# A change to a kernel

A Trainium2 kernel in raw Bass. Each change is traced through the code before it is run; then its result is given, and at the end why.

## The inputs

The reference program's inputs, by name, type and shape:

~~~text
L0_attn_hidden_states: float32 [8, 256, 256]
L0_attn_Wq: float32 [192, 256]
L0_attn_Wk: float32 [192, 256]
L0_attn_Wv: float32 [384, 256]
L0_attn_Wb: float32 [6, 256]
L0_attn_Wa: float32 [6, 256]
L0_attn_A_log: float32 [6]
L0_attn_dt_bias: float32 [6]
L0_attn_conv_wq: float32 [192, 4]
L0_attn_conv_wk: float32 [192, 4]
L0_attn_conv_wv: float32 [384, 4]
L0_attn_Wg: float32 [384, 256]
L0_attn_norm_w: float32 [64]
L0_attn_Wo: float32 [256, 384]
L0_ffn_weight: float32 [256, 256]
L0_ffn_rram_variation: float32 [256, 256]
~~~

## The kernel

This version passes the check below. Parts that the changes do not touch are left out, as marked.

~~~python
from contextlib import ExitStack
import concourse.bass as bass
from concourse import mybir
ALU = mybir.AluOpType
ACT = mybir.ActivationFunctionType
AX = mybir.AxisListType
F32 = mybir.dt.float32
I32 = mybir.dt.int32
BF16 = mybir.dt.bfloat16
P = 128
B, T, HID = 8, 256, 256
H, DK, DV, TAPS = 6, 32, 64, 4
CH = 32
NC = T // CH
PAIRS = B // 2
G3 = 3
U = G3 * NC
TOK = 2 * T
TT = TOK // P
KT = HID // P
CONV_TILES, GATE_TILES = 6, 3
VTILE_LO, VTILE_HI, VTILE_B = 3, 4, 5
HALF = CH // 2
CONV_DEPTH = 4
SLOT = [(j + CONV_DEPTH - 1) % CONV_DEPTH for j in range(CONV_TILES)]
UH = U // 2
EPS_K = 1e-6
EPS_O = 1e-5 * DK
EPS_LN = 1e-5
TH_X, TH_W, SC_W = 0.33, 0.2, 0.6
RSQRT_MAGIC = 0x5F3759DF
C_QUARTER, C_REP, C_TRI, C_STRICT, C_ONES, C_IDENT = 0, 4, 132, 260, 388, 516
# ... lines 33 to 35 left out
        self.eng, self.sem, self.n = eng, sem, 0
    def counted(self, instruction):
        self.n += 1
        instruction.then_inc(self.sem, 1)
        return self.n
    def until(self, n):
        self.eng.wait_ge(self.sem, n)
    def __call__(self, instruction):
        self.until(self.counted(instruction))
def program(nc, x, x_t, w_proj, w_conv, w_ab, a_log, dt_bias, norm_w, w_out, w_ffn, w_rram, consts, out):
    ctx = ExitStack()
    with ctx:
        def sb(name, shape, dt=F32):
            return ctx.enter_context(nc.sbuf_tensor(name, shape, dt))
        def pb(name, shape, dt=F32):
            return ctx.enter_context(nc.psum_tensor(name, shape, dt))
        def sem(name):
            return ctx.enter_context(nc.semaphore(name))
        def view(flat, start, *sizes, dt=F32):
            n = 1
            for size in sizes:
                n *= size
            words = n if dt == F32 else n // 2
            v = flat[:, start:start + words]
            if dt != F32:
                v = v.bitcast(dt)
            names = "abcde"[:len(sizes)]
            return v.rearrange(f"p ({' '.join(names)}) -> p {' '.join(names)}",
                               **dict(zip(names[1:], sizes[1:])))
        cst = sb("cst", [P, C_END])
        xt = sb("xt", [P, KT, B * T])
# ... lines 67 to 73 left out
        wsplit = sb("wsplit", [P, 3, KT, HID], BF16)
# ... lines 75 to 142 left out
        (v_o, v_n), (r_o, r_n), (t_o, t_n) = ((t[:, 0:U], t[:, U:]) for t in (v_all, r_all, t_all))
        o_ch = view(conv_buf, 0, GATE_TILES, TOK)
        hid = view(hid_buf, 0, TT, HID)
        x1 = view(x1_buf, 0, TT, HID)
        res = x1
        pos = view(tok_buf, 0, TT, HID, dt=BF16)
        xq = view(tok_buf, TT * HID // 2, TT, HID, dt=BF16)
        xq_t = view(tok_buf, TT * HID, TT, KT, P, dt=BF16)
        stats = sb("stats", [P, TT, 6])
        mv = sb("mv", [P, TT, 2])
        y_out = hid
        UF = U // 2
        end_sq = raw[:, :, :, :].rearrange("p d b t -> p (d b t)")[:, 0:U * DV].rearrange(
            "p (g c v) -> p g c v", g=G3, c=NC)
        end_hid = v_tok[:, :, :, :, :].rearrange("p g c h v -> p (g c h v)")[:, 0:TT * HID].rearrange(
            "p (b s c) -> p b s c", b=2, s=2)
        end_x1 = kq[:, :, :, :].rearrange("p g k t -> p (g k t)")[:, 0:TT * HID].rearrange(
            "p (b s c) -> p b s c", b=2, s=2)
# ... lines 161 to 163 left out
        pj = pb("pj", [P, 2, 512])
        fr = pb("fr", [P, 3, 512])
        pc = pb("pc", [P, 512])
        po = pb("po", [P, 512])
        pg = pb("pg", [P, 512])
        y_bank = (pg, pj[:, 1, :])
        turn_bank = (fr[:, 2, :], pj[:, 0, :])
        ld_const, ld_conv, ld_x0, ld_x, ld_wproj, ld_wrest, ld_small, ld_wout, ld_res, hid_moved = (
            sem(n) for n in ("ld_const", "ld_conv", "ld_x0", "ld_x", "ld_wproj", "ld_wrest", "ld_small",
                             "ld_wout", "ld_res", "hid_moved"))
        zeroed, vec_own, act_own, ffn_ready = (sem(n) for n in ("zeroed", "vec_own", "act_own", "ffn_ready"))
        proj_done, tile_out, silu_done, kc_part, on_scaled = (
            sem(n) for n in ("proj_done", "tile_out", "silu_done", "kc_part", "on_scaled"))
# ... lines 177 to 186 left out
        x32_done, p_mm, p_done, merge_mm, tt_done, rv_done = (
            sem(n) for n in ("x32_done", "p_mm", "p_done", "merge_mm", "tt_done", "rv_done"))
        ks_mm, r_done, u_mm, u_done, s_mm, s_done, sdec_done, o_mm, o_out = (
            sem(n) for n in ("ks_mm", "r_done", "u_mm", "u_done", "s_mm", "s_done", "sdec_done", "o_mm",
                             "o_out"))
        gate_mm, gate_done = (sem(n) for n in ("gate_mm", "gate_done"))
        osq_done, on_done, og_done, y_mm, y_in, xq_done, xqt_mm, xqt_done, ffn_mm, ffn_in, out_done = (
            sem(n) for n in ("osq_done", "on_done", "og_done", "y_mm", "y_in", "xq_done", "xqt_mm",
                             "xqt_done", "ffn_mm", "ffn_in", "out_done"))
        end_x, end_squared, end_gated, end_y, end_ternary = (
            sem(n) for n in ("end_x", "end_squared", "end_gated", "end_y", "end_ternary"))
        end_turned, end_moved, end_ffn, end_out, end_stored = (
            sem(n) for n in ("end_turned", "end_moved", "end_ffn", "end_out", "end_stored"))
        N_SMALL = 4
        block = ctx.enter_context(nc.Block())
        def after(eng, semaphore, count, k, per_pair):
            eng.wait_ge(semaphore, k * per_pair + count)
# ... lines 204 to 215 left out
        def first(k):
            return k == 0
        def last(k):
            return k == PAIRS - 1
        @block.sync
        def _(sp):
# ... lines 222 to 225 left out
            sp.dma_start(nw[:, :], norm_w).then_inc(ld_small, 16)
            sp.dma_start(alog[:, :], a_log.to_broadcast([P, H])).then_inc(ld_small, 16)
            sp.dma_start(dtb[:, :], dt_bias.to_broadcast([P, H])).then_inc(ld_small, 16)
            sp.dma_start(xt[:, :, TOK:], x_t.rearrange("k p n -> p k n")[:, :, TOK:]).then_inc(ld_x, 16)
            sp.dma_start(wf[:, :, :], w_ffn.rearrange("k p n -> p k n")).then_inc(hid_moved, 16)
            sp.dma_start(wr[:, :, :], w_rram.rearrange("k p n -> p k n")).then_inc(hid_moved, 16)
            sp.dma_start(wout[:, :, :], w_out.rearrange("k p n -> p k n")).then_inc(ld_wout, 16)
            x_pairs = x.rearrange("(q b) t c -> q (b t) c", b=2)
            out_pairs = out.rearrange("(q b) t c -> q (b t) c", b=2)
            def load_residual(k):
                after(sp, on_scaled, 1, k, 1)
                sp.dma_start(res[:, :, :], x_pairs[k, :, :].rearrange(
                    "(n p) c -> p n c", p=P)).then_inc(ld_res, 16)
            def store(k):
                for n in range(2):
                    after(sp, out_done, n + 1, k, 2)
                    sp.dma_start(out_pairs[k, n * T:(n + 1) * T, :].rearrange(
                        "(n p) c -> p n c", p=P), y_out[:, 2 * n:2 * n + 2, :]).then_inc(hid_moved, 16)
            load_residual(0)
            for k in range(1, PAIRS - 1):
                load_residual(k)
                store(k - 1)
            sp.wait_ge(tt_done, 2 * PAIRS)
            sp.dma_start(end_x1.rearrange("p b s c -> p (b s) c"), x_pairs[PAIRS - 1, :, :].rearrange(
                "(n p) c -> p n c", p=P)).then_inc(end_x, 16)
            out_last = out_pairs[PAIRS - 1, :, :].rearrange("(b s p) c -> p b s c", b=2, s=2)
            store(PAIRS - 2)
            for s in range(2):
                sp.wait_ge(end_out, 2 * (s + 1))
                sp.dma_start(out_last[:, :, s, :], end_hid[:, :, s, :]).then_inc(end_stored, 16)
            sp.wait_ge(hid_moved, 16 * 2 * PAIRS)
            sp.wait_ge(end_stored, 32)
        @block.tensor
        def _(pe):
# ... lines 260 to 264 left out
            def project(k, j):
                if not first(k):
                    if j < 2:
                        after(pe, dexp_done, 0, k, 1)
                    if j == 1:
                        after(pe, y_in, 0, k - 1, 2)
                if not (first(k) and j < 2):
                    after(pe, tile_out, j - 1, k, CONV_TILES)
                for t in range(KT):
# ... lines 274 to 358 left out
                    mm = by_head(po[:, g * DV:(g + 1) * DV], a_t[:, k % 2, g * NC + c, :], u_sb[:, g, :],
                                 start=(c == 0 and g == 0), stop=True, skip_group_check=True)
                mm.then_inc(o_mm, 1)
            def project_out(k, part):
                if part == 0:
                    after(pe, og_done, GATE_TILES, k, GATE_TILES)
                for n in range(2 * part, 2 * part + 2):
                    for j in range(GATE_TILES):
                        mm = pe.matmul(y_bank[part][:, (n % 2) * HID:(n % 2 + 1) * HID],
                                       o_ch[:, j, n * P:(n + 1) * P], wout[:, j, :],
                                       start=(j == 0), stop=(j == GATE_TILES - 1))
                    if n % 2:
                        mm.then_inc(y_mm, 1)
            def feed_forward(k):
                after(pe, xq_done, 1, k, 1)
                after(pe, gate_done, GATE_TILES, k, GATE_TILES)
                for n in range(TT):
                    for t in range(KT):
                        mm = pe.transpose(pg[:, :].bitcast(BF16)[:, (n * KT + t) * P:(n * KT + t + 1) * P],
                                          xq[:, n, t * P:(t + 1) * P], identb[:, :])
                mm.then_inc(xqt_mm, 1)
            def feed_forward_products(k, part):
                if part == 0:
                    after(pe, xqt_done, 1, k, 1)
                    if not last(k):
                        after(pe, tt_done, 2, k + 1, 2)
                for n in range(2 * part, 2 * part + 2):
                    for t in range(KT):
                        for w in range(3):
                            mm = pe.matmul(fr[:, n // 2, (n % 2) * HID:(n % 2 + 1) * HID], xq_t[:, n, t, :],
                                           wsplit[:, w, t, :], start=(t == 0 and w == 0),
                                           stop=(t == KT - 1 and w == 2))
                    if n % 2:
                        mm.then_inc(ffn_mm, 1)
            def end_project_out(s):
                pe.wait_ge(end_gated, GATE_TILES * (s + 1))
                for b in range(2):
                    for j in range(GATE_TILES):
                        mm = pe.matmul(y_bank[s][:, b * HID:(b + 1) * HID],
                                       o_ch[:, j, b * T + s * P:b * T + (s + 1) * P], wout[:, j, :],
                                       start=(j == 0), stop=(j == GATE_TILES - 1))
                mm.then_inc(end_y, 1)
            def end_transposes(s):
                pe.wait_ge(end_ternary, s + 1)
                for b in range(2):
                    for t in range(KT):
                        mm = pe.transpose(turn_bank[s].bitcast(BF16)[:, (b * KT + t) * P:(b * KT + t + 1) * P],
                                          end_xq[:, b, s, t * P:(t + 1) * P], identb[:, :])
                mm.then_inc(end_turned, 1)
            def end_feed_forward(s):
                pe.wait_ge(end_moved, s + 1)
                for b in range(2):
                    for t in range(KT):
                        for w in range(3):
                            mm = pe.matmul(fr[:, s, b * HID:(b + 1) * HID],
                                           end_xq_t[:, s, (b * KT + t) * P:(b * KT + t + 1) * P],
                                           wsplit[:, w, t, :], start=(t == 0 and w == 0),
                                           stop=(t == KT - 1 and w == 2))
                mm.then_inc(end_ffn, 1)
            def turn(k, front, tail):
                if front and not first(k):
                    project(k + 1, 0)
# ... lines 421 to 500 left out
            turn(PAIRS - 1, False, True)
            end_project_out(0)
            end_project_out(1)
            end_transposes(0)
            end_feed_forward(0)
            end_transposes(1)
            end_feed_forward(1)
        @block.scalar
        def _(act):
            act.dma_start(wconv[:, :, :], w_conv.rearrange("j p m -> p j m")).then_inc(ld_conv, 16)
            act.dma_start(cst[:, :], consts).then_inc(ld_const, 16)
            def tile_out_of_psum(k, j):
                after(act, proj_done, j + 1, k, CONV_TILES)
                if not first(k) or j >= CONV_DEPTH:
                    after(act, silu_done, j + 1 - CONV_DEPTH if j >= CONV_DEPTH else 0, k, CONV_TILES)
                if not first(k) and j == 1:
                    after(act, y_mm, 0, k - 1, 2)
                bank = pj[:, j % 2, :].rearrange("p (b t) -> p b t", b=2)
                act.activation(raw[:, SLOT[j], :, TAPS - 1:], bank, ACT.Copy)
                act.activation(conv[:, SLOT[j], :, :], bank, ACT.Identity,
                               scale=wconv[:, j, TAPS - 1:TAPS]).then_inc(tile_out, 1)
            def silu(k, j):
                after(act, conv_done[j], 1, k, 1)
                if not first(k) and j < 3:
                    after(act, ga_mm, 0, k, G3)
                    after(act, kq_tok_done, 0, k, 1)
                if not first(k) and j >= 3:
                    after(act, v_tok_done, 0, k, 1)
                    if k > 1:
                        after(act, ffn_in, 0, k - 1, 2)
                A, N = slice(0, 64), slice(64, P)
                both = slice(0, P)
                moves = {
                    0: [(both, None, kq[:, 0:2, 1, :])],
                    1: [(both, None, kq[:, 0:2, 0, :])],
                    2: [(A, 0, kq[A, 2, 1, :]), (A, 1, kq[N, 2, 1, :]),
                        (N, 0, kq[A, 2, 0, :]), (N, 1, kq[N, 2, 0, :])],
                    3: [(both, None, v_ch[:, 0:2, 0, :])],
                    4: [(both, None, v_ch[:, 0:2, 1, :])],
                    5: [(A, 0, v_ch[A, 2, 0, :]), (A, 1, v_ch[N, 2, 0, :]),
                        (N, 0, v_ch[A, 2, 1, :]), (N, 1, v_ch[N, 2, 1, :])],
                }[j]
                for rows, b, dst in moves:
                    src = slice(0, 2) if b is None else b
                    e = act.activation(dst, conv[rows, SLOT[j], src, :], ACT.Silu)
                e.then_inc(silu_done, 1)
# ... lines 547 to 590 left out
            def o_square(k, front):
# ... lines 592 to 595 left out
                act.activation(o_sq.rearrange("p u v -> p (u v)"),
                               o_all[:, :, :, :].rearrange("p g c v -> p (g c v)"),
                               ACT.Square).then_inc(osq_done, 1)
            def end_square(s):
                act.wait_ge(o_out, (PAIRS - 1) * NC + (s + 1) * NC // 2)
                if s == 0:
                    act.wait_ge(merge_mm, 2 * PAIRS)
                chunks = slice(s * NC // 2, (s + 1) * NC // 2)
                act.activation(end_sq[:, :, chunks, :], o_all[:, :, chunks, :], ACT.Square).then_inc(end_squared, 1)
            def end_move(s):
                act.wait_ge(end_turned, s + 1)
# ... lines 607 to 612 left out
            def turn(k, front, tail):
                handoff(k, front)
                for c in range(NC):
                    if front and c == 2:
                        silu(k + 1, 2)
                    if front and c == 4:
                        square(k + 1)
                    if front and 6 <= c < 8:
                        gate_silu(k, c - 5)
                    if not front and 3 <= c < 6:
                        gate_silu(k, c - 3)
                    u_out(k, c)
                    if tail and c == 1:
                        ternary_out(k - 1)
                    if front and c == 0:
                        silu(k + 1, 0)
                    if front and c == 1:
                        silu(k + 1, 1)
                        tile_out_of_psum(k + 1, 3)
                    if front and c == 2:
                        tile_out_of_psum(k + 1, 4)
                        silu(k + 1, 3)
                    if front and c == 3:
                        silu(k + 1, 4)
                    o_out_of_psum(k, c)
                    if front and c == 5:
                        gate_silu(k, 0)
                    if not front and c == 3:
                        end_square(0)
                    if front and c == 0:
                        tile_out_of_psum(k + 1, 1)
                        tile_out_of_psum(k + 1, 2)
                    if front and c == 2:
                        tile_out_of_psum(k + 1, 5)
                    if front and c == 3:
                        exp_d(k + 1)
                        silu(k + 1, 5)
                    if front and c == 4:
                        after(act, v_tok_done, 1, k + 1, 1)
                if front:
                    o_square(k, front)
                else:
                    end_square(1)
            act.wait_ge(ld_conv, 16)
            act.wait_ge(zeroed, 1)
            for j in range(CONV_DEPTH):
# ... lines 659 to 734 left out
            def turn(k, front):
                for c in range(NC):
                    if 1 <= c < NC - 1:
                        decay_state(k, c)
                    if front and c == 2:
                        g_masked(k + 1)
                    if front and c == 4:
                        k_decayed(k + 1)
                        d_masked(k + 1)
                        c_masked(k + 1)
                if front:
                    v_scaled(k + 1)
# ... lines 747 to 756 left out
        def _(dve):
            own = OwnResults(dve, vec_own)
            x16_final = [0, 0]
            def rsqrt_estimate(y, v, t):
                own(dve.tensor_scalar(t.bitcast(I32), v.bitcast(I32), 1, None, ALU.logical_shift_right))
                own(dve.tensor_scalar(y.bitcast(I32), t.bitcast(I32), -1, RSQRT_MAGIC, ALU.mult, ALU.add))
            def rsqrt_newton(y, v, t):
                own(dve.tensor_tensor(t, y, y, ALU.mult))
                own(dve.scalar_tensor_tensor(out=t, in0=t, scalar=-0.5, in1=v, op0=ALU.mult, op1=ALU.mult))
                own(dve.scalar_tensor_tensor(out=y, in0=t, scalar=1.5, in1=y, op0=ALU.add, op1=ALU.mult))
            def rsqrt(y, v, t):
                rsqrt_estimate(y, v, t)
                for _ in range(3):
                    rsqrt_newton(y, v, t)
            def conv_taps(k, j):
                after(dve, tile_out, j + 1, k, CONV_TILES)
                for m in range(TAPS - 1):
                    d = SLOT[j]
                    e = dve.scalar_tensor_tensor(out=conv[:, d, :, :], in0=raw[:, d, :, m:m + T],
                                                 scalar=wconv[:, j, m:m + 1], in1=conv[:, d, :, :],
                                                 op0=ALU.mult, op1=ALU.add)
                    if m < TAPS - 2:
                        own(e)
                    else:
                        e.then_inc(conv_done[j], 1)
# ... lines 782 to 885 left out
            def inverse(k, n):
                after(dve, y32_done, 1, k, 1)
                after(dve, merge_mm, n + 1, k, 2)
                if not first(k):
                    after(dve, u_mm, 0, k, NC)
                units = slice(n * UH, (n + 1) * UH)
                dve.tensor_tensor(t_t[:, units, :], y32[:, units, :],
                                  fr[:, (2, 0)[n], 0:UH * CH].rearrange("p (u t) -> p u t", u=UH),
                                  ALU.subtract).then_inc(tt_done, 1)
            def handoff(k, front, tail):
                dve.tensor_scalar(eps_o[:, :, :], ss[:, :, 1, :], EPS_O, EPS_O * EPS_K, ALU.mult, ALU.add)
                if front:
                    conv_taps(k + 1, 0)
                if tail:
                    attention_sum(k - 1, 0)
                inverse(k, 0)
                if tail:
                    attention_sum(k - 1, 1)
                inverse(k, 1)
            def residual(k, c):
                if c > 0:
# ... lines 907 to 920 left out
            def head_norm(k, tail):
# ... lines 922 to 925 left out
                                             op0=ALU.mult, op1=ALU.add))
                if tail:
                    rsqrt(r_all[:, :], v_all[:, :], t_all[:, :])
                else:
                    rsqrt(r_o, v_o, t_o)
                units = o_all[:, :, :, :].rearrange("p g c v -> p (g c) v")
                dve.tensor_tensor(units, units, r_o.unsqueeze(2).to_broadcast([P, U, DV]),
                                  ALU.mult).then_inc(on_scaled, 1)
                after(dve, on_scaled, 1, k, 1)
                if not first(k):
# ... lines 936 to 946 left out
            def gated(k):
                after(dve, on_done, 1, k, 1)
                after(dve, gate_done, GATE_TILES, k, GATE_TILES)
                for j in range(GATE_TILES):
                    dve.scalar_tensor_tensor(out=o_ch[:, j, :], in0=o_ch[:, j, :], scalar=nw[:, j:j + 1],
                                             in1=gate[:, j, :], op0=ALU.mult, op1=ALU.mult).then_inc(og_done, 1)
            def moments(src):
                for n in range(TT):
                    read = own.counted(dve.bn_stats(stats[:, n, :], src[:, n, :]))
                own.until(read)
                for n in range(TT):
                    read = own.counted(dve.bn_aggr(mv[:, n, :], stats[:, n, :]))
                own.until(read)
                own(dve.tensor_scalar(v_n, mv[:, :, 1], EPS_LN, None, ALU.add))
            def normalize(src, dst, done):
                for n in range(TT):
                    e = dve.tensor_scalar(dst[:, n, :], src[:, n, :], mv[:, n, 0:1], r_n[:, n:n + 1],
                                          ALU.subtract, ALU.mult)
                    if done is None:
                        own(e)
                    elif n % 2:
                        e.then_inc(done, 1)
            def attention_sum(k, n):
                if n == 0:
                    dve.wait_ge(ld_res, (k + 1) * 16)
                    after(dve, hid_moved, 32, k, 32)
                after(dve, y_mm, n + 1, k, 2)
                dve.tensor_tensor(hid[:, 2 * n:2 * n + 2, :].rearrange("p n c -> p (n c)"), y_bank[n][:, :],
                                  res[:, 2 * n:2 * n + 2, :].rearrange("p n c -> p (n c)"),
                                  ALU.add).then_inc(y_in, 1)
            def first_norm(k):
                after(dve, y_in, 2, k, 2)
                moments(hid)
                rsqrt(r_n, v_n, t_n)
            def ternary(k):
                normalize(hid, x1, None)
                if not last(k):
                    after(dve, kg_done, 1, k + 1, 1)
                own(dve.tensor_scalar(pos[:, :, :], x1[:, :, :], TH_X, None, ALU.is_gt))
                dve.scalar_tensor_tensor(out=xq[:, :, :], in0=x1[:, :, :], scalar=-TH_X, in1=pos[:, :, :],
                                         op0=ALU.is_lt, op1=ALU.subtract).then_inc(xq_done, 1)
            def feed_forward_sum(k):
                for n in range(2):
                    after(dve, ffn_mm, n + 1, k, 2)
                    dve.tensor_tensor(hid[:, 2 * n:2 * n + 2, :].rearrange("p n c -> p (n c)"), fr[:, n, :],
                                      x1[:, 2 * n:2 * n + 2, :].rearrange("p n c -> p (n c)"),
                                      ALU.add).then_inc(ffn_in, 1)
            head_v, head_r = ([a[:, UF:U], a[:, 0:UF]] for a in (v_all, r_all))
            def end_head_sums(s):
                chunks = slice(s * NC // 2, (s + 1) * NC // 2)
                m = m_o[:, 0:UF].rearrange("p (g c) -> p g c", g=G3)
                dve.wait_ge(end_squared, s + 1)
                own(dve.tensor_reduce(m, end_sq[:, :, chunks, :], AX.X, ALU.add))
                own(dve.scalar_tensor_tensor(out=head_v[s].rearrange("p (g c) -> p g c", g=G3), in0=m,
                                             scalar=1.0 / DV, in1=eps_o[:, :, chunks], op0=ALU.mult, op1=ALU.add))
# ... lines 1002 to 1017 left out
            def end_gate(s):
                dve.wait_ge(gate_done, GATE_TILES * PAIRS)
                for j in range(GATE_TILES):
                    o_half, g_half = (a[:, j, :].rearrange("p (b s t) -> p b s t", b=2, s=2)[:, :, s, :]
                                      for a in (o_ch, gate))
                    dve.scalar_tensor_tensor(out=o_half, in0=o_half, scalar=nw[:, j:j + 1], in1=g_half,
                                             op0=ALU.mult, op1=ALU.mult).then_inc(end_gated, 1)
            def end_factors(s):
                for b in range(2):
                    e = own.counted(dve.bn_stats(stats[:, b, :], end_hid[:, b, s, :]))
                own.until(e)
                for b in range(2):
                    e = own.counted(dve.bn_aggr(mv[:, b, :], stats[:, b, :]))
                own.until(e)
                own(dve.tensor_scalar(v_n[:, 0:2], mv[:, 0:2, 1], EPS_LN, None, ALU.add))
                rsqrt(r_n[:, 0:2], v_n[:, 0:2], t_n[:, 0:2])
            def end_first_norm(s):
                dve.wait_ge(end_x, 16)
                dve.wait_ge(end_y, s + 1)
                own(dve.tensor_tensor(end_hid[:, :, s, :], y_bank[s].rearrange("p (b c) -> p b c", b=2)
                                      if s else pg[:, :].rearrange("p (b c) -> p b c", b=2),
                                      end_x1[:, :, s, :], ALU.add))
                end_factors(s)
                for b in range(2):
                    e = own.counted(dve.tensor_scalar(end_x1[:, b, s, :], end_hid[:, b, s, :], mv[:, b, 0:1],
                                                      r_n[:, b:b + 1], ALU.subtract, ALU.mult))
                own.until(e)
                own(dve.tensor_scalar(end_pos[:, :, s, :], end_x1[:, :, s, :], TH_X, None, ALU.is_gt))
                dve.scalar_tensor_tensor(out=end_xq[:, :, s, :], in0=end_x1[:, :, s, :], scalar=-TH_X,
                                         in1=end_pos[:, :, s, :], op0=ALU.is_lt,
                                         op1=ALU.subtract).then_inc(end_ternary, 1)
            def end_second_norm(s):
                dve.wait_ge(end_ffn, s + 1)
                own(dve.tensor_tensor(end_hid[:, :, s, :], fr[:, s, :].rearrange("p (b c) -> p b c", b=2),
                                      end_x1[:, :, s, :], ALU.add))
                end_factors(s)
                for b in range(2):
                    dve.tensor_scalar(end_hid[:, b, s, :], end_hid[:, b, s, :], mv[:, b, 0:1], r_n[:, b:b + 1],
                                      ALU.subtract, ALU.mult).then_inc(end_out, 1)
            def turn(k, front, tail):
                handoff(k, front, tail)
                for c in range(NC):
                    residual(k, c)
                    if tail and c == 0:
                        first_norm(k - 1)
                    if front and c == 1:
                        conv_taps(k + 1, 2)
                    if tail and c == 2:
                        feed_forward_sum(k - 1)
                    if front and c == 2:
                        conv_taps(k + 1, 3)
                    if front and c == 3:
# ... lines 1070 to 1072 left out
                    if not front and c == 4:
                        end_head_sums(0)
                    if tail and c == 3:
                        moments(hid)
                    both = (r_all[:, UF:], v_all[:, UF:], t_all[:, UF:])
                    if not front and c == 5:
                        rsqrt_estimate(*both)
                        rsqrt_newton(*both)
                    if not front and c == 6:
                        rsqrt_newton(*both)
                        rsqrt_newton(*both)
                        end_head_scale(0)
                    if not front and c == 7:
                        end_to_channels(0)
                        end_gate(0)
                        normalize(hid, y_out, out_done)
                    if front and c == 5:
                        scaled_operands(k + 1)
                    if front and c == 6:
# ... lines 1092 to 1094 left out
                        for i in range(8, 12):
                            substitute(k + 1, i)
                    next_state(k, c)
                    if tail and c == 0:
                        ternary(k - 1)
                    if front and c == 0:
                        conv_taps(k + 1, 1)
                    if front and c == 1:
                        pair_parameters(k + 1)
                    if front and c == 2:
# ... lines 1105 to 1117 left out
                if front:
                    halves(k + 1)
                    head_norm(k, tail)
                    gated(k)
                    if tail:
                        normalize(hid, y_out, out_done)
            dve.wait_ge(ld_conv, 16)
            for j in (0, 1):
                conv_taps(0, j)
# ... lines 1127 to 1208 left out
def kernel(L0_attn_hidden_states, L0_attn_Wq, L0_attn_Wk, L0_attn_Wv, L0_attn_Wb, L0_attn_Wa, L0_attn_A_log,
# ... lines 1210 to 1241 left out
    aps = {name: nc.dram_tensor(name, a.shape, mybir.dt.from_np(a.dtype), kind="ExternalInput").ap()
           for name, a in arrays.items()}
    out = nc.dram_tensor("out", (B, T, HID), F32, kind="ExternalOutput").ap()
# ... lines 1245 to 1247 left out
~~~

## The check

Each version is built for the chip and then run in the instruction-level simulator with its race detector on. The run must end, and the outputs must be finite and agree with the reference within bounds. A version can fail by a data race, a semaphore race, a deadlock, NaN or inf, wrong values, a read of memory that it has not written, or a refusal by the build. The simulator fills memory that was never written with NaN and refuses most reads of bytes that still belong to an earlier tile.

## Change 1, to the kernel above

~~~diff
--- before.py
+++ after.py
@@ -144,12 +144,12 @@
         o_ch = view(conv_buf, 0, GATE_TILES, TOK)
         hid = view(hid_buf, 0, TT, HID)
         x1 = view(x1_buf, 0, TT, HID)
-        res = x1
         pos = view(tok_buf, 0, TT, HID, dt=BF16)
         xq = view(tok_buf, TT * HID // 2, TT, HID, dt=BF16)
         xq_t = view(tok_buf, TT * HID, TT, KT, P, dt=BF16)
         stats = sb("stats", [P, TT, 6])
         mv = sb("mv", [P, TT, 2])
+        shift = sb("shift", [P, TT])
         y_out = hid
         UF = U // 2
         end_sq = raw[:, :, :, :].rearrange("p d b t -> p (d b t)")[:, 0:U * DV].rearrange(
@@ -166,11 +166,12 @@
         pc = pb("pc", [P, 512])
         po = pb("po", [P, 512])
         pg = pb("pg", [P, 512])
-        y_bank = (pg, pj[:, 1, :])
+        y_bank = (pg, fr[:, 1, :])
+        end_bank = (pg[:, :], pj[:, 1, :])
         turn_bank = (fr[:, 2, :], pj[:, 0, :])
-        ld_const, ld_conv, ld_x0, ld_x, ld_wproj, ld_wrest, ld_small, ld_wout, ld_res, hid_moved = (
+        ld_const, ld_conv, ld_x0, ld_x, ld_wproj, ld_wrest, ld_small, ld_wout, hid_moved = (
             sem(n) for n in ("ld_const", "ld_conv", "ld_x0", "ld_x", "ld_wproj", "ld_wrest", "ld_small",
-                             "ld_wout", "ld_res", "hid_moved"))
+                             "ld_wout", "hid_moved"))
         zeroed, vec_own, act_own, ffn_ready = (sem(n) for n in ("zeroed", "vec_own", "act_own", "ffn_ready"))
         proj_done, tile_out, silu_done, kc_part, on_scaled = (
             sem(n) for n in ("proj_done", "tile_out", "silu_done", "kc_part", "on_scaled"))
@@ -190,11 +191,11 @@
             sem(n) for n in ("ks_mm", "r_done", "u_mm", "u_done", "s_mm", "s_done", "sdec_done", "o_mm",
                              "o_out"))
         gate_mm, gate_done = (sem(n) for n in ("gate_mm", "gate_done"))
-        osq_done, on_done, og_done, y_mm, y_in, xq_done, xqt_mm, xqt_done, ffn_mm, ffn_in, out_done = (
-            sem(n) for n in ("osq_done", "on_done", "og_done", "y_mm", "y_in", "xq_done", "xqt_mm",
-                             "xqt_done", "ffn_mm", "ffn_in", "out_done"))
-        end_x, end_squared, end_gated, end_y, end_ternary = (
-            sem(n) for n in ("end_x", "end_squared", "end_gated", "end_y", "end_ternary"))
+        osq_done, on_done, og_done, y_mm, norm_in, x1_done, xq_done, xqt_mm, xqt_done, ffn_mm, ffn_in, out_done = (
+            sem(n) for n in ("osq_done", "on_done", "og_done", "y_mm", "norm_in", "x1_done", "xq_done",
+                             "xqt_mm", "xqt_done", "ffn_mm", "ffn_in", "out_done"))
+        end_squared, end_gated, end_y, end_normed, end_ternary = (
+            sem(n) for n in ("end_squared", "end_gated", "end_y", "end_normed", "end_ternary"))
         end_turned, end_moved, end_ffn, end_out, end_stored = (
             sem(n) for n in ("end_turned", "end_moved", "end_ffn", "end_out", "end_stored"))
         N_SMALL = 4
@@ -230,26 +231,15 @@
             sp.dma_start(wf[:, :, :], w_ffn.rearrange("k p n -> p k n")).then_inc(hid_moved, 16)
             sp.dma_start(wr[:, :, :], w_rram.rearrange("k p n -> p k n")).then_inc(hid_moved, 16)
             sp.dma_start(wout[:, :, :], w_out.rearrange("k p n -> p k n")).then_inc(ld_wout, 16)
-            x_pairs = x.rearrange("(q b) t c -> q (b t) c", b=2)
             out_pairs = out.rearrange("(q b) t c -> q (b t) c", b=2)
-            def load_residual(k):
-                after(sp, on_scaled, 1, k, 1)
-                sp.dma_start(res[:, :, :], x_pairs[k, :, :].rearrange(
-                    "(n p) c -> p n c", p=P)).then_inc(ld_res, 16)
             def store(k):
                 for n in range(2):
                     after(sp, out_done, n + 1, k, 2)
                     sp.dma_start(out_pairs[k, n * T:(n + 1) * T, :].rearrange(
                         "(n p) c -> p n c", p=P), y_out[:, 2 * n:2 * n + 2, :]).then_inc(hid_moved, 16)
-            load_residual(0)
-            for k in range(1, PAIRS - 1):
-                load_residual(k)
-                store(k - 1)
-            sp.wait_ge(tt_done, 2 * PAIRS)
-            sp.dma_start(end_x1.rearrange("p b s c -> p (b s) c"), x_pairs[PAIRS - 1, :, :].rearrange(
-                "(n p) c -> p n c", p=P)).then_inc(end_x, 16)
             out_last = out_pairs[PAIRS - 1, :, :].rearrange("(b s p) c -> p b s c", b=2, s=2)
-            store(PAIRS - 2)
+            for k in range(PAIRS - 1):
+                store(k)
             for s in range(2):
                 sp.wait_ge(end_out, 2 * (s + 1))
                 sp.dma_start(out_last[:, :, s, :], end_hid[:, :, s, :]).then_inc(end_stored, 16)
@@ -266,8 +256,6 @@
                 if not first(k):
                     if j < 2:
                         after(pe, dexp_done, 0, k, 1)
-                    if j == 1:
-                        after(pe, y_in, 0, k - 1, 2)
                 if not (first(k) and j < 2):
                     after(pe, tile_out, j - 1, k, CONV_TILES)
                 for t in range(KT):
@@ -359,14 +347,24 @@
                     mm = by_head(po[:, g * DV:(g + 1) * DV], a_t[:, k % 2, g * NC + c, :], u_sb[:, g, :],
                                  start=(c == 0 and g == 0), stop=True, skip_group_check=True)
                 mm.then_inc(o_mm, 1)
+            ident = cst[:, C_IDENT:C_IDENT + P]
             def project_out(k, part):
+                if part == 0:
+                    after(pe, gate_done, GATE_TILES, k, GATE_TILES)
+                else:
+                    after(pe, p_done, 2, k + 1, 2)
+                for n in range(2 * part, 2 * part + 2):
+                    for t in range(KT):
+                        cols = slice((n % 2) * HID + t * P, (n % 2) * HID + (t + 1) * P)
+                        pe.matmul(y_bank[part][:, cols], xt[:, t, k * TOK + n * P:k * TOK + (n + 1) * P], ident,
+                                  start=(n % 2 == 0 and t == 0), stop=False, skip_group_check=True)
                 if part == 0:
                     after(pe, og_done, GATE_TILES, k, GATE_TILES)
                 for n in range(2 * part, 2 * part + 2):
                     for j in range(GATE_TILES):
                         mm = pe.matmul(y_bank[part][:, (n % 2) * HID:(n % 2 + 1) * HID],
                                        o_ch[:, j, n * P:(n + 1) * P], wout[:, j, :],
-                                       start=(j == 0), stop=(j == GATE_TILES - 1))
+                                       start=False, stop=(j == GATE_TILES - 1), skip_group_check=True)
                     if n % 2:
                         mm.then_inc(y_mm, 1)
             def feed_forward(k):
@@ -379,25 +377,40 @@
                 mm.then_inc(xqt_mm, 1)
             def feed_forward_products(k, part):
                 if part == 0:
+                    after(pe, x1_done, 1, k, 1)
                     after(pe, xqt_done, 1, k, 1)
                     if not last(k):
                         after(pe, tt_done, 2, k + 1, 2)
                 for n in range(2 * part, 2 * part + 2):
+                    pe.matmul(fr[:, n // 2, (n % 2) * HID:(n % 2 + 1) * HID], ident, x1[:, n, :],
+                              start=True, stop=False)
                     for t in range(KT):
                         for w in range(3):
                             mm = pe.matmul(fr[:, n // 2, (n % 2) * HID:(n % 2 + 1) * HID], xq_t[:, n, t, :],
-                                           wsplit[:, w, t, :], start=(t == 0 and w == 0),
+                                           wsplit[:, w, t, :], start=False,
                                            stop=(t == KT - 1 and w == 2))
                     if n % 2:
                         mm.then_inc(ffn_mm, 1)
             def end_project_out(s):
+                if s == 0:
+                    after(pe, gate_done, GATE_TILES, PAIRS - 1, GATE_TILES)
+                for b in range(2):
+                    rows = slice((PAIRS - 1) * TOK + b * T + s * P, (PAIRS - 1) * TOK + b * T + (s + 1) * P)
+                    for t in range(KT):
+                        pe.matmul(end_bank[s][:, b * HID + t * P:b * HID + (t + 1) * P], xt[:, t, rows], ident,
+                                  start=(b == 0 and t == 0), stop=False, skip_group_check=True)
                 pe.wait_ge(end_gated, GATE_TILES * (s + 1))
                 for b in range(2):
                     for j in range(GATE_TILES):
-                        mm = pe.matmul(y_bank[s][:, b * HID:(b + 1) * HID],
+                        mm = pe.matmul(end_bank[s][:, b * HID:(b + 1) * HID],
                                        o_ch[:, j, b * T + s * P:b * T + (s + 1) * P], wout[:, j, :],
-                                       start=(j == 0), stop=(j == GATE_TILES - 1))
+                                       start=False, stop=(j == GATE_TILES - 1), skip_group_check=True)
                 mm.then_inc(end_y, 1)
+            def end_residual(s):
+                pe.wait_ge(end_normed, 2 * (s + 1))
+                for b in range(2):
+                    pe.matmul(fr[:, s, b * HID:(b + 1) * HID], ident, end_x1[:, b, s, :],
+                              start=(b == 0), stop=False, skip_group_check=True)
             def end_transposes(s):
                 pe.wait_ge(end_ternary, s + 1)
                 for b in range(2):
@@ -412,8 +425,8 @@
                         for w in range(3):
                             mm = pe.matmul(fr[:, s, b * HID:(b + 1) * HID],
                                            end_xq_t[:, s, (b * KT + t) * P:(b * KT + t + 1) * P],
-                                           wsplit[:, w, t, :], start=(t == 0 and w == 0),
-                                           stop=(t == KT - 1 and w == 2))
+                                           wsplit[:, w, t, :], start=False,
+                                           stop=(t == KT - 1 and w == 2), skip_group_check=True)
                 mm.then_inc(end_ffn, 1)
             def turn(k, front, tail):
                 if front and not first(k):
@@ -501,8 +514,10 @@
             turn(PAIRS - 1, False, True)
             end_project_out(0)
             end_project_out(1)
+            end_residual(0)
             end_transposes(0)
             end_feed_forward(0)
+            end_residual(1)
             end_transposes(1)
             end_feed_forward(1)
         @block.scalar
@@ -596,6 +611,25 @@
                 act.activation(o_sq.rearrange("p u v -> p (u v)"),
                                o_all[:, :, :, :].rearrange("p g c v -> p (g c v)"),
                                ACT.Square).then_inc(osq_done, 1)
+            def normed(k, n, src, dst):
+                return act.activation(dst[:, n, :], src, ACT.Identity, scale=r_n[:, n:n + 1], bias=shift[:, n:n + 1])
+            def first_normed(k):
+                after(act, norm_in, 1, k, 2)
+                for n in range(TT):
+                    e = normed(k, n, y_bank[n // 2][:, (n % 2) * HID:(n % 2 + 1) * HID], x1)
+                e.then_inc(x1_done, 1)
+            def feed_forward_out(k):
+                after(act, hid_moved, 32, k, 32)
+                for n in range(2):
+                    after(act, ffn_mm, n + 1, k, 2)
+                    act.activation(hid[:, 2 * n:2 * n + 2, :].rearrange("p n c -> p (n c)"), fr[:, n, :],
+                                   ACT.Copy).then_inc(ffn_in, 1)
+            def second_normed(k):
+                after(act, norm_in, 2, k, 2)
+                for n in range(TT):
+                    e = normed(k, n, hid[:, n, :], y_out)
+                    if n % 2:
+                        e.then_inc(out_done, 1)
             def end_square(s):
                 act.wait_ge(o_out, (PAIRS - 1) * NC + (s + 1) * NC // 2)
                 if s == 0:
@@ -624,6 +658,8 @@
                     u_out(k, c)
                     if tail and c == 1:
                         ternary_out(k - 1)
+                    if not front and c == NC - 1:
+                        second_normed(k - 1)
                     if front and c == 0:
                         silu(k + 1, 0)
                     if front and c == 1:
@@ -642,6 +678,10 @@
                     if front and c == 0:
                         tile_out_of_psum(k + 1, 1)
                         tile_out_of_psum(k + 1, 2)
+                    if tail and c == 0:
+                        first_normed(k - 1)
+                    if tail and c == 2:
+                        feed_forward_out(k - 1)
                     if front and c == 2:
                         tile_out_of_psum(k + 1, 5)
                     if front and c == 3:
@@ -651,6 +691,8 @@
                         after(act, v_tok_done, 1, k + 1, 1)
                 if front:
                     o_square(k, front)
+                    if tail:
+                        second_normed(k - 1)
                 else:
                     end_square(1)
             act.wait_ge(ld_conv, 16)
@@ -896,11 +938,7 @@
                 dve.tensor_scalar(eps_o[:, :, :], ss[:, :, 1, :], EPS_O, EPS_O * EPS_K, ALU.mult, ALU.add)
                 if front:
                     conv_taps(k + 1, 0)
-                if tail:
-                    attention_sum(k - 1, 0)
                 inverse(k, 0)
-                if tail:
-                    attention_sum(k - 1, 1)
                 inverse(k, 1)
             def residual(k, c):
                 if c > 0:
@@ -926,6 +964,7 @@
                                              op0=ALU.mult, op1=ALU.add))
                 if tail:
                     rsqrt(r_all[:, :], v_all[:, :], t_all[:, :])
+                    shifts()
                 else:
                     rsqrt(r_o, v_o, t_o)
                 units = o_all[:, :, :, :].rearrange("p g c v -> p (g c) v")
@@ -952,45 +991,32 @@
                                              in1=gate[:, j, :], op0=ALU.mult, op1=ALU.mult).then_inc(og_done, 1)
             def moments(src):
                 for n in range(TT):
-                    read = own.counted(dve.bn_stats(stats[:, n, :], src[:, n, :]))
+                    read = own.counted(dve.bn_stats(stats[:, n, :], src(n)))
                 own.until(read)
                 for n in range(TT):
                     read = own.counted(dve.bn_aggr(mv[:, n, :], stats[:, n, :]))
                 own.until(read)
                 own(dve.tensor_scalar(v_n, mv[:, :, 1], EPS_LN, None, ALU.add))
-            def normalize(src, dst, done):
-                for n in range(TT):
-                    e = dve.tensor_scalar(dst[:, n, :], src[:, n, :], mv[:, n, 0:1], r_n[:, n:n + 1],
-                                          ALU.subtract, ALU.mult)
-                    if done is None:
-                        own(e)
-                    elif n % 2:
-                        e.then_inc(done, 1)
-            def attention_sum(k, n):
-                if n == 0:
-                    dve.wait_ge(ld_res, (k + 1) * 16)
-                    after(dve, hid_moved, 32, k, 32)
-                after(dve, y_mm, n + 1, k, 2)
-                dve.tensor_tensor(hid[:, 2 * n:2 * n + 2, :].rearrange("p n c -> p (n c)"), y_bank[n][:, :],
-                                  res[:, 2 * n:2 * n + 2, :].rearrange("p n c -> p (n c)"),
-                                  ALU.add).then_inc(y_in, 1)
+            def shifts():
+                dve.scalar_tensor_tensor(out=shift[:, :], in0=mv[:, :, 0], scalar=-1.0, in1=r_n,
+                                         op0=ALU.mult, op1=ALU.mult).then_inc(norm_in, 1)
             def first_norm(k):
-                after(dve, y_in, 2, k, 2)
-                moments(hid)
+                after(dve, y_mm, 2, k, 2)
+                moments(lambda n: y_bank[n // 2][:, (n % 2) * HID:(n % 2 + 1) * HID])
+                if not first(k):
+                    after(dve, out_done, 2, k - 1, 2)
                 rsqrt(r_n, v_n, t_n)
+                shifts()
+            def second_moments(k):
+                after(dve, ffn_in, 2, k, 2)
+                moments(lambda n: hid[:, n, :])
             def ternary(k):
-                normalize(hid, x1, None)
+                after(dve, x1_done, 1, k, 1)
                 if not last(k):
                     after(dve, kg_done, 1, k + 1, 1)
                 own(dve.tensor_scalar(pos[:, :, :], x1[:, :, :], TH_X, None, ALU.is_gt))
                 dve.scalar_tensor_tensor(out=xq[:, :, :], in0=x1[:, :, :], scalar=-TH_X, in1=pos[:, :, :],
                                          op0=ALU.is_lt, op1=ALU.subtract).then_inc(xq_done, 1)
-            def feed_forward_sum(k):
-                for n in range(2):
-                    after(dve, ffn_mm, n + 1, k, 2)
-                    dve.tensor_tensor(hid[:, 2 * n:2 * n + 2, :].rearrange("p n c -> p (n c)"), fr[:, n, :],
-                                      x1[:, 2 * n:2 * n + 2, :].rearrange("p n c -> p (n c)"),
-                                      ALU.add).then_inc(ffn_in, 1)
             head_v, head_r = ([a[:, UF:U], a[:, 0:UF]] for a in (v_all, r_all))
             def end_head_sums(s):
                 chunks = slice(s * NC // 2, (s + 1) * NC // 2)
@@ -1022,9 +1048,9 @@
                                       for a in (o_ch, gate))
                     dve.scalar_tensor_tensor(out=o_half, in0=o_half, scalar=nw[:, j:j + 1], in1=g_half,
                                              op0=ALU.mult, op1=ALU.mult).then_inc(end_gated, 1)
-            def end_factors(s):
+            def end_factors(bank):
                 for b in range(2):
-                    e = own.counted(dve.bn_stats(stats[:, b, :], end_hid[:, b, s, :]))
+                    e = own.counted(dve.bn_stats(stats[:, b, :], bank[:, b * HID:(b + 1) * HID]))
                 own.until(e)
                 for b in range(2):
                     e = own.counted(dve.bn_aggr(mv[:, b, :], stats[:, b, :]))
@@ -1032,28 +1058,25 @@
                 own(dve.tensor_scalar(v_n[:, 0:2], mv[:, 0:2, 1], EPS_LN, None, ALU.add))
                 rsqrt(r_n[:, 0:2], v_n[:, 0:2], t_n[:, 0:2])
             def end_first_norm(s):
-                dve.wait_ge(end_x, 16)
                 dve.wait_ge(end_y, s + 1)
-                own(dve.tensor_tensor(end_hid[:, :, s, :], y_bank[s].rearrange("p (b c) -> p b c", b=2)
-                                      if s else pg[:, :].rearrange("p (b c) -> p b c", b=2),
-                                      end_x1[:, :, s, :], ALU.add))
-                end_factors(s)
+                if s == 0:
+                    dve.wait_ge(out_done, 2 * (PAIRS - 1))
+                end_factors(end_bank[s])
                 for b in range(2):
-                    e = own.counted(dve.tensor_scalar(end_x1[:, b, s, :], end_hid[:, b, s, :], mv[:, b, 0:1],
-                                                      r_n[:, b:b + 1], ALU.subtract, ALU.mult))
-                own.until(e)
+                    e = dve.tensor_scalar(end_x1[:, b, s, :], end_bank[s][:, b * HID:(b + 1) * HID], mv[:, b, 0:1],
+                                          r_n[:, b:b + 1], ALU.subtract, ALU.mult)
+                    e.then_inc(end_normed, 1)
+                dve.wait_ge(end_normed, 2 * (s + 1))
                 own(dve.tensor_scalar(end_pos[:, :, s, :], end_x1[:, :, s, :], TH_X, None, ALU.is_gt))
                 dve.scalar_tensor_tensor(out=end_xq[:, :, s, :], in0=end_x1[:, :, s, :], scalar=-TH_X,
                                          in1=end_pos[:, :, s, :], op0=ALU.is_lt,
                                          op1=ALU.subtract).then_inc(end_ternary, 1)
             def end_second_norm(s):
                 dve.wait_ge(end_ffn, s + 1)
-                own(dve.tensor_tensor(end_hid[:, :, s, :], fr[:, s, :].rearrange("p (b c) -> p b c", b=2),
-                                      end_x1[:, :, s, :], ALU.add))
-                end_factors(s)
+                end_factors(fr[:, s, :])
                 for b in range(2):
-                    dve.tensor_scalar(end_hid[:, b, s, :], end_hid[:, b, s, :], mv[:, b, 0:1], r_n[:, b:b + 1],
-                                      ALU.subtract, ALU.mult).then_inc(end_out, 1)
+                    dve.tensor_scalar(end_hid[:, b, s, :], fr[:, s, b * HID:(b + 1) * HID], mv[:, b, 0:1],
+                                      r_n[:, b:b + 1], ALU.subtract, ALU.mult).then_inc(end_out, 1)
             def turn(k, front, tail):
                 handoff(k, front, tail)
                 for c in range(NC):
@@ -1062,8 +1085,6 @@
                         first_norm(k - 1)
                     if front and c == 1:
                         conv_taps(k + 1, 2)
-                    if tail and c == 2:
-                        feed_forward_sum(k - 1)
                     if front and c == 2:
                         conv_taps(k + 1, 3)
                     if front and c == 3:
@@ -1073,7 +1094,7 @@
                     if not front and c == 4:
                         end_head_sums(0)
                     if tail and c == 3:
-                        moments(hid)
+                        second_moments(k - 1)
                     both = (r_all[:, UF:], v_all[:, UF:], t_all[:, UF:])
                     if not front and c == 5:
                         rsqrt_estimate(*both)
@@ -1081,11 +1102,11 @@
                     if not front and c == 6:
                         rsqrt_newton(*both)
                         rsqrt_newton(*both)
+                        shifts()
                         end_head_scale(0)
                     if not front and c == 7:
                         end_to_channels(0)
                         end_gate(0)
-                        normalize(hid, y_out, out_done)
                     if front and c == 5:
                         scaled_operands(k + 1)
                     if front and c == 6:
@@ -1095,10 +1116,10 @@
                         for i in range(8, 12):
                             substitute(k + 1, i)
                     next_state(k, c)
+                    if front and c == 0:
+                        conv_taps(k + 1, 1)
                     if tail and c == 0:
                         ternary(k - 1)
-                    if front and c == 0:
-                        conv_taps(k + 1, 1)
                     if front and c == 1:
                         pair_parameters(k + 1)
                     if front and c == 2:
@@ -1119,8 +1140,6 @@
                     halves(k + 1)
                     head_norm(k, tail)
                     gated(k)
-                    if tail:
-                        normalize(hid, y_out, out_done)
             dve.wait_ge(ld_conv, 16)
             for j in (0, 1):
                 conv_taps(0, j)
~~~

### Trace

1. Hunks in order.
- Names: `res` goes, and `shift` [128,4] F32 is added. `y_bank[1]` moves from pj bank 1 to fr bank 1, and `end_bank` is pg and pj bank 1.
- Semaphores: `ld_res`, `y_in`, `end_x` go; `norm_in`, `x1_done`, `end_normed` come.
- sync: the residual loads go, and `store(k)` runs for k = 0..2.
- PE: `project` loses its `y_in` wait. `project_out` seeds the bank with xt times `ident`. `feed_forward_products` seeds with x1. `end_project_out` and the new `end_residual` seed likewise.
- ACT: `first_normed`, `feed_forward_out` and `second_normed` are added and placed in `turn`.
- DVE: `attention_sum`, `normalize` and `feed_forward_sum` go. `shifts` and `second_moments` come. `moments` and `end_factors` read PSUM. `ternary(k-1)` now follows `conv_taps(k+1, 1)`.

2. PSUM seed in `project_out`. For part 0 the four seed matmuls cover columns 0:128, 128:256, 256:384 and 384:512, with start only on the first. The Trainium skill's PSUM page says the start matmul clears the written-bits of the whole bank, and that a matmul without it overwrites where the bit is clear and adds where it is set. The other three seeds therefore overwrite, and the three wout products per 256 columns add. xt block t transposed by `ident` gives x's rows with channels t*128 onward, so the residual lands in its own columns. The arithmetic closes.

3. Seed in `feed_forward_products`. In each bank n = 0 starts, adds six products and stops; n = 1 then starts on the other 256 columns. The second start clears the first group's bits but not its data, and that group is complete. `ident` transposed times x1[:, n] is x1. In `end_residual`, b = 0 starts and b = 1 overwrites clear bits, then `end_feed_forward` adds with start=False. This closes too.

4. Is `y_bank[1]` = fr bank 1 free? The seed of part 1 waits `p_done` to 2(k+1)+2. `inverse` reads fr banks 2 and 0, not 1. The writers of the products are left out, so no finding rests there. Its readers are DVE's `bn_stats`, completed by `own.until(read)`, and ACT's `first_normed`. The next printed overwrite is `feed_forward_products`, which waits `x1_done`. Bank pg is rewritten by `feed_forward` after `xq_done`, itself behind DVE's `x1_done` wait. DVE and ACT reads of a y bank are separated by `norm_in`.

5. Who writes shift, r_n and mv before ACT reads them? `first_norm(k)` runs `rsqrt`, whose steps are all waited, then `shifts()` increments `norm_in`. For k = 0 the value is 1 and ACT waits 1; the second `shifts()` makes 2 and `second_normed(0)` waits 2. For k = 1 the values are 3 and 4. The next `first_norm` waits `out_done` before replacing r_n, and `shifts()` follows that wait. This handshake closes.

6. `ffn_in` has changed engine. The old increments were on DVE:
`feed_forward_sum(k - 1)` at `tail and c == 2`.
The new ones are only in ACT's `feed_forward_out`, two per pair. Who waits on `ffn_in`? In the printed code DVE's `second_moments`, and also ACT's own `silu`, which no hunk alters:
`if not first(k) and j >= 3:` ... `if k > 1: after(act, ffn_in, 0, k - 1, 2)`.
With `eng.wait_ge(semaphore, k * per_pair + count)` this is `ffn_in` >= 2(k-1). The question is whether ACT reaches the increments before this wait.

7. ACT order in `turn(0)`: front, no tail, because there is no earlier pair. `silu(1, 3)` has k = 1, so it makes no `ffn_in` wait. Nothing increments, and `ffn_in` = 0 at the end.

8. ACT order in `turn(1)`, c = 0 and 1: `u_out(1,0)`, `silu(2,0)`, `o_out_of_psum(1,0)`, `tile_out_of_psum(2,1)` and `(2,2)`, `first_normed(0)`. `tile_out_of_psum(2,1)` waits `y_mm` >= 2, which `project_out(0, ·)` supplies without needing `first_normed(0)`. Then at c = 1: `u_out(1,1)`, `ternary_out(0)`, `silu(2,1)`, `tile_out_of_psum(2,3)`, `o_out_of_psum(1,1)`.

9. `turn(1)`, c = 2, in printed order:
`silu(k + 1, 2)`; `u_out(1, 2)`; `tile_out_of_psum(k + 1, 4)`; `silu(k + 1, 3)`; `o_out_of_psum(1, 2)`; and only after that `if tail and c == 2: feed_forward_out(k - 1)`.
`silu(2, 3)` has k = 2 > 1 and waits `ffn_in` >= 2. The only increments that can give 2 are the two activations of `feed_forward_out(0)`, which stand later on the same ACT queue. The value is 0.

10. Can anything get round this? The sequencer reads its instructions in order, and the Trainium skill's TensorE page calls ScalarE's queue strict FIFO, so a later ACTIVATE cannot pass the blocked one. No other printed instruction increments `ffn_in`. Before the change DVE supplied the 2 from its own queue, so ACT could sit in `silu(2, 3)` until it came. Later fronts have the same shape: `silu(3, 3)` in `turn(2)` wants 4 with 2 present.

11. What follows on the other engines? DVE's `second_moments(0)` at c = 3 wants `ffn_in` >= 2 and never gets it. ACT never reaches `o_out_of_psum(1, 2)` or `second_normed(0)`, so `out_done` stays 0 and sync's `store(0)` stops. The cycle lies within ACT alone, so no timing opens it.

12. Remaining places. `hid` is guarded in `feed_forward_out` by `hid_moved` >= 32 for k = 0, the two weight loads. The DVE move of `ternary` after `conv_taps(k+1, 1)` needs only `tile_out` for j = 1, which ACT issues before `first_normed`. In the last turn there is no front and so no `silu`. `end_residual(0)` waits `end_normed` 2, and DVE reached that only past `out_done` 6, so ACT's reads of fr bank 0 are over. Each new DVE instruction has at most one PSUM tensor input; in the `tensor_scalar` calls of `end_first_norm` and `end_second_norm` that read PSUM, `mv` and `r_n` are pointer scalars in SBUF.

13. Weighing. The seeds, banks and norm handshake show no fault before `turn(1)`, c = 2. The self-wait of ACT on `ffn_in` is met on every schedule. The forecast is that the run stops there with the engines waiting for ever, before any output is stored.

Verdict before the run: it deadlocks (chance of passing: 3 in 100).

### Result

The version deadlocked.

~~~text
DeadlockException: Deadlock detected!
simulate(): machine quiescent with 51 timeline(s) still parked — deadlock:
  core 0 I-1522: parked on SemWait { wait: SyncWait { sync_type: semaphore, id: 166, ant_name: Some("o_out"), wait_mode: sem_ge_imm, wait_value: Some(11), wait_reg: None }, receive_overhead_ns: 29 }
  core 0 I-3873: parked on SemWait { wait: SyncWait { sync_type: semaphore, id: 179, ant_name: Some("ffn_in"), wait_mode: sem_ge_imm, wait_value: Some(2), wait_reg: None }, receive_overhead_ns: 8 }
[cut]
~~~

## Trying a fix

Steps 6 to 10 found it. The second parked line, I-3873 on `ffn_in` >= 2, is the wait of `silu(2, 3)`, whose increments stand later on the same ACT queue. The first, `o_out` >= 11, fits 8 + 3, the chunk output behind it. The list is cut. `feed_forward_out` has to come before that `silu`.

~~~diff
--- before.py
+++ after.py
@@ -668,4 +668,6 @@
                     if front and c == 2:
                         tile_out_of_psum(k + 1, 4)
+                        if tail:
+                            feed_forward_out(k - 1)
                         silu(k + 1, 3)
                     if front and c == 3:
@@ -681,5 +683,5 @@
                     if tail and c == 0:
                         first_normed(k - 1)
-                    if tail and c == 2:
+                    if not front and c == 2:
                         feed_forward_out(k - 1)
                     if front and c == 2:
~~~

ACT now increments `ffn_in` before `silu(k + 1, 3)` asks for it, and whatever that wait orders stays ordered. The moved call needs `ffn_mm`; the old kernel needed those products at the same ACT point, after `tile_out_of_psum(k + 1, 4)`, which stays ahead. `hid_moved` needs only the preceding pair's store. The last turn keeps its place. The risk is a second fault in later turns or in left-out lines, which the deadlock hid. Chance of passing: 66 in 100.

The patched version passed the check.

The run confirms that ACT gets past `silu(2, 3)` and that no second fault follows under the check; the patched version was not run on a chip. The patch cures the fault and keeps the whole change. It gives up having `silu(k + 1, 3)` and `o_out_of_psum(k, 2)` issued ahead of the copies out of `fr`. The forecast's "`hid_moved` needs only the preceding pair's store" is false for pair 0, which needs the two weight loads.

## Why change 1 failed

The rule is in the code: a wait on one engine's stream cannot be met by increments that stand later on that stream. Before the change DVE's separate stream supplied `ffn_in`, so ACT could sit in its wait until they came. A chip would hang too, because ACT runs one instruction stream and the Trainium skill's TensorE page calls ScalarE's queue strict FIFO (chip not run).

The trace in hindsight. The forecast was right, and by the true cause. Step 9 decided it; steps 6, 7 and 10 supply the threshold, the starting 0 and the lack of another source. Step 5 has one false phrase, "Who writes shift, r_n and mv before ACT reads them?": `normed` gives ACT `r_n` and `shift` only, never `mv`. Step 1's "`moments` and `end_factors` read PSUM" is too broad: `moments` reads PSUM when `first_norm` calls it, but `second_moments` passes it `hid`, which is in SBUF. Nothing in the finding rests on either. The recounted waits stand, among them 2(k-1) and `out_done` 6. The clean findings of steps 2 to 5 and 12 could not be tested by the deadlocked run beyond the point where it stopped; the pass of the patched version supports them. Step 4 left the writers of the products in bank 1 open because those lines are left out.

To carry over. When a semaphore's increments move to another engine, list every wait on that semaphore and check that none stands earlier in the new engine's own stream than the increments it needs, on every loop trip where the wait is active.
